# A change to a kernel

A Trainium2 kernel in raw Bass. Each change is traced through the code before it is run; then its result is given, and at the end why.

## The inputs

The reference program's inputs, by name, type and shape:

~~~text
x: float32 [4, 128, 64, 64]
L0_conv_w1: float32 [64, 128]
L0_conv_b1: float32 [64]
L0_conv_a1: float32 []
L0_conv_w2: float32 [64, 128]
L0_conv_b2: float32 [64]
L0_conv_a2: float32 []
L0_conv_wa: float32 [128, 128]
L0_conv_ba: float32 [128]
L0_conv_aa: float32 []
L1_attn_W1: float32 [256, 16]
L1_attn_b1: float32 [16]
L1_attn_w2: float32 [16, 1]
L1_attn_b2: float32 [1]
L1_ffn_gate_w: float32 [64, 128]
L1_ffn_gate_b: float32 [64]
L1_ffn_weight1: float32 [64, 129, 512]
L1_ffn_weight2: float32 [64, 513, 128]
~~~

## The kernel

This version passes the check below. Parts that the changes do not touch are left out, as marked.

~~~python
import concourse.bass as bass
from concourse import mybir
from contextlib import ExitStack
BATCH, CH, TOK = 4, 128, 4096
HALF = CH // 2
CHUNK = 512
NCH = TOK // CHUNK
BLK = 128
NBLK = TOK // BLK
PER = CHUNK // BLK
AH = 16
KEYS = CH // AH
UNITS = 4
EXP, HID, OUT = 64, 512, 128
GRP = EXP // 4
PAIR = 2
PPC = NBLK // PAIR
PAIRS = NCH * PPC
SKIP = 2
GN_EPS, LN_EPS, DEN_EPS = 1e-5, 1e-5, 1e-10
_COLS = [("ident", 128), ("gmat", 128), ("tri", 128), ("w12", 128), ("wa", 128), ("gw", 64), ("w1a", 128),
         ("w1b", 8 * 128), ("w2k", 4 * 32), ("ba", 128), ("b12", 1), ("a12", 1), ("b1", 1), ("b2", 1),
# ... lines 23 to 27 left out
NPACK = _n
def blocks_before(c):
    return PER * c * (c + 1) // 2
NB = blocks_before(NCH)
class Block:
    def __init__(self, n, c, jb, diag, first, last):
        self.n, self.c, self.jb, self.diag, self.first, self.last = n, c, jb, diag, first, last
        self.off = 0 if diag is None else BLK * diag
        self.par = self.ring = None
def each_block(eng, emit):
    prev = None
    for c in range(NCH):
        n0, full = blocks_before(c), PER * c
        def blk(jb, ring, diag=None):
            x = Block(n0 + jb, c, jb, diag, isinstance(jb, int) and jb == 0, diag == PER - 1)
            x.par, x.ring = ring % 2, ring
            return x
# ... lines 45 to 60 left out
def hybrid_kernel(nc, x, pack, sel, wg, b1all, b2all, out, y2_dram, p_dram, eo_dram):
    f32, bf16 = mybir.dt.float32, mybir.dt.bfloat16
    ALU = mybir.AluOpType
    ACT = mybir.ActivationFunctionType
    AXX = mybir.AxisListType.X
    mm = nc.tensor.matmul
    ctx = ExitStack()
    with ctx:
        def sb(name, shape):
            return ctx.enter_context(nc.sbuf_tensor(name, shape, f32))
        def sem(name):
            return ctx.enter_context(nc.semaphore(name))
        PK = sb("packed", [128, NPACK])
        X = sb("residual", [128, TOK])
        XN = sb("normed_channels", [128, TOK])
        E1 = sb("e1_and_minus_max", [HALF + 1, TOK])
        E2 = sb("e2", [HALF, TOK])
        VT = sb("asm_tokens", [128, NBLK, 128])
        XT = sb("normed_tokens", [128, NBLK, 128])
        F = sb("query_part", [128, TOK])
        SA = sb("conv_prob_sums", [128, TOK])
        S = sb("tanh_slots", [128, UNITS, 4, CHUNK])
        PROB = sb("conv_probs", [128, 2, PAIR, CHUNK])
        E2R = sb("e2_and_ones_ring", [HALF + 1, PER, PAIR * BLK])
        VR = sb("asm_ring", [128, PER, PAIR * 128])
        EB = sb("exp_scores", [128, 2, CHUNK])
        DS = sb("exp_sums", [128, 2, CHUNK])
        ACCS = sb("context_copy", [128, CHUNK])
        RD = sb("recip_denominator", [128, CHUNK])
        B = sb("key_part", [128, TOK // KEYS])
        BR = sb("key_part_ring", [128, PER, CH // KEYS])
        XR = sb("value_ring", [128, PER, 128])
        ONES = sb("ones", [128, 128])
        M1 = sb("row_max_all", [128, NBLK])
        NM = sb("rows", [NBLK, 128])
        ST = sb("stats", [128, NBLK, 6])
        MV = sb("mean_var", [128, NBLK, 2])
        RS = sb("rstd", [128, NBLK])
        SM = sb("small", [128, 16])
        PL = sb("pooled", [128, EXP, BATCH])
        T1 = sb("tmp_low", [128, CHUNK])
        T2 = sb("tmp_high", [128, CHUNK])
        TOP = M1[0:EXP, 0:8]
        MX = T1[:, 0:4 * NBLK].rearrange("p (i h) -> p i h", h=4)
        flat = S[:, :, :, :].rearrange("p a b c -> p (a b c)")
        CA = XN[:, :]
# ... lines 107 to 110 left out
        PT = flat[:, 0:NBLK * EXP].rearrange("p (k e) -> p k e", e=EXP)
        LOG, REM, SELP = E1[0:EXP, :], E2[0:EXP, :], F[0:EXP, :]
        WG = [SA[:, :], XN[:, :]]
        W1G = [w[:, 0:2048].rearrange("p (e h) -> p e h", e=4) for w in WG]
        W2G = [w[:, 2048:4096].rearrange("p (e c o) -> p e c o", e=4, c=4) for w in WG]
        SELB = XC2[0:EXP, 2048:4096]
        B1A = PROB[0:EXP, 0, 0, :]
        B2A = PROB[0:EXP, 0, 1, 0:OUT]
        HS = X[:, 0:HID]
        HT = X[:, 1024:1536].rearrange("p (c m) -> p c m", c=4)
        ES = VT[:, 0:GRP, :]
        EO = XT[0:EXP, 0:BATCH, :]
        YF = [F[:, :], flat[:, 0:TOK]]
        PF = [E1[0:EXP, :], E2[0:EXP, :]]
        PS = ctx.enter_context(nc.psum_tensor("ps", [128, 8, 512], f32))
        ACC, DEN, PVB = PS[:, 4, :], PS[:, 5, :], PS[:, 6, :]
        def pk(k, rows=128):
            a, z = _AT[k]
            return PK[0:rows, a:z]
        w1b = pk("w1b").rearrange("p (r m) -> p r m", r=KEYS)
        w2k = pk("w2k").rearrange("p (k m) -> p k m", k=4)
        s_const = sem("consts_loaded")
        s_ones = sem("ones_set")
        s_x = sem("x_to_norm_loaded")
        s_xr = sem("x_residual_loaded")
# ... lines 136 to 151 left out
        s_mxq = sem("max_scores_ready")
        s_mxd = sem("max_scores_used")
        s_m1 = sem("row_max_ready")
        s_nm = sem("minus_max_ready")
        s_nmr = sem("minus_max_row_loaded")
        s_cz = sem("conv_sums_cleared")
        s_cr = sem("conv_rings_ready")
        s_qk = sem("conv_scores_ready")
# ... lines 160 to 166 left out
        s_cm = sem("conv_scaled")
        s_cx = sem("conv_residual_added")
        s_xt = sem("tokens_ready")
        s_kr = sem("query_and_key_parts_ready")
# ... lines 171 to 202 left out
        SECTIONS = {
# ... lines 204 to 208 left out
        def uses(section, step, i):
            n = 0
            for name, count in SECTIONS[section]:
                if name == step:
                    break
                n += count + (count == 1 and name not in ("den", "row"))
            n += i
            lone, at = [], 0
            for name, count in SECTIONS[section]:
                at += count
                if count == 1 and name not in ("den", "row"):
                    lone.append(at)
                    at += 1
            return n % 2, sum(1 for k in range(n % 2, n, 2) if k not in lone)
        def total(*sections):
            return [sum(TOTALS[k][p] for k in sections) for p in range(2)]
        TOTALS = {}
# ... lines 226 to 230 left out
        PRO, ITER = total("prep", "fin"), total("ln", "prep", "gate", "fin")
        def before(section, b, p):
            first = isinstance(b, int) and b == 0
            if section == "prep":
                return 0 if first else (b - 1) * ITER[p] + PRO[p] + total("ln")[p]
            if section == "fin":
                return total("prep")[p] if first else (b - 1) * ITER[p] + PRO[p] + total("ln", "prep", "gate")[p]
            n = b * ITER[p] + PRO[p]
            if section == "gate":
                last = isinstance(b, int) and b == BATCH - 1
                n = n + (total("ln") if last else total("ln", "prep"))[p]
            return n
        def bank(section, step, i=0):
            return PS[:, 6 + uses(section, step, i)[0], :]
        def used(section, step, i=0):
            return s_wf[uses(section, step, i)[0]]
        def written(section, step, i=0):
            return s_wr[uses(section, step, i)[0]]
        def bank_ready(eng, section, b, step, i=0):
            p, n = uses(section, step, i)
            eng.wait_ge(s_wr[p], before(section, b, p) + n + 1)
        def bank_free(eng, section, b, step, i=0, alone=False):
            p, n = uses(section, step, i)
            (wait_alone if alone else wait)(eng, s_wf[p], before(section, b, p) + n + 1)
        def bank_read(eng, section, b, step, i=0):
            p, n = uses(section, step, i)
            eng.wait_ge(s_wf[p], before(section, b, p) + n + 2)
        def wait(eng, sm, value):
            eng.wait_ge(sm, value)
        def wait_alone(eng, sm, value):
            eng.wait_ge(sm, value)
            eng.sem_inc(s_alone, 1)
        def schedule(eng, prep, conv_alone, finalize, norm, attend, gate):
            prep(0)
# ... lines 265 to 275 left out
        def beside(cur):
            if cur is None or cur.c < SKIP or (cur.c == NCH - 1 and cur.diag is not None):
                return None
            return cur.n - blocks_before(SKIP)
        def alone_pairs(eng, emit):
            for u in range(PER):
                emit(u, u, u == 0)
            with eng.Fori(1, PAIRS // PER) as h:
                for u in range(PER):
                    emit(PER * h + u, u, False)
        def cols(p):
            if isinstance(p, int):
                return p // PPC * CHUNK, p % PPC * (PAIR * BLK)
            return (p // PPC) * CHUNK, (p % PPC) * (PAIR * BLK)
        block = ctx.enter_context(nc.Block())
        @block.sync
        def _(sp):
            sp.dma_start(PK[:, :], pack).then_inc(s_const, 16)
            def prep(b):
                if not isinstance(b, int):
                    wait_alone(sp, s_kr, b)
                sp.dma_start(XN[:, :], rows(x, b)).then_inc(s_x, 16)
                sp.wait_ge(s_nm, b + 1)
                sp.dma_start(E1[HALF:HALF + 1, :], NM[:, :]).then_inc(s_nmr, 16)
            def rows(dram, b):
                return dram[b] if isinstance(b, int) else dram[bass.ds(b, 1), :, :].rearrange("a c t -> (a c) t")
            def conv_alone():
                pass
            def finalize(b):
                if not isinstance(b, int):
                    wait_alone(sp, s_y2, 16 * b)
                    wait_alone(sp, s_lv, 2 * b)
                sp.dma_start(X[:, :], rows(x, b)).then_inc(s_xr, 16)
                sp.wait_ge(s_rr, b + 1)
                sp.dma_start(E1[HALF:HALF + 1, :], NM[:, :]).then_inc(s_rrl, 16)
            def norm(b):
                pass
            def attend(b, conv):
                wait_alone(sp, s_dx, (b + 1) * NCH)
                sp.dma_start(rows(y2_dram, b), X[:, :]).then_inc(s_y2, 16)
            def gate(b):
                wait_alone(sp, s_sp, b + 1)
                sp.dma_start(rows(p_dram, b), SELP).then_inc(s_p, 16)
            def load_experts(g):
                sp.dma_start(WG[g % 2], wg[g]).then_inc(s_w[g % 2], 16)
            def attend_last(b, conv):
                if not conv:
                    sp.wait_ge(s_cx, NCH * BATCH)
                    sp.wait_ge(s_kr, BATCH)
                    load_experts(0)
                    load_experts(1)
                attend(b, conv)
            schedule(sp, prep, conv_alone, finalize, norm, attend_last, gate)
            sp.wait_ge(s_pl, BATCH)
            sp.dma_start(SELB, sel).then_inc(s_ec, 16)
            sp.dma_start(B1A, b1all).then_inc(s_ec, 16)
            sp.dma_start(B2A, b2all).then_inc(s_ec, 16)
            def load_final(b):
                sp.dma_start(YF[b % 2], y2_dram[b]).then_inc(s_fl[b % 2], 16)
                sp.dma_start(PF[b % 2], p_dram[b]).then_inc(s_fl[b % 2], 16)
            for g in range(2, GRP):
                if g == GRP - 1:
                    sp.wait_ge(s_y2, BATCH * 16)
                    sp.wait_ge(s_p, BATCH * 16)
                    load_final(0)
                    load_final(1)
                sp.wait_ge(s_wu, g - 1)
                load_experts(g)
            sp.wait_ge(s_oc, GRP)
            eo_v = eo_dram.rearrange("b (g q) o -> q b g o", q=4)
            for q in range(4):
                sp.dma_start(eo_v[q], ES[32 * q:32 * q + BATCH, :, :]).then_inc(s_eo, 16)
            sp.wait_ge(s_eo, 64)
            sp.dma_start(EO, eo_dram.rearrange("b e o -> e b o")).then_inc(s_eol, 16)
            for b in range(1, BATCH):
                sp.wait_ge(s_fa, NCH * b)
                sp.dma_start(out[b - 1], YF[(b - 1) % 2]).then_inc(s_out[(b - 1) % 2], 16)
                if b + 1 < BATCH:
                    sp.wait_ge(s_out[(b + 1) % 2], 16)
                    load_final(b + 1)
            sp.wait_ge(s_fa, NCH * BATCH)
            sp.dma_start(out[BATCH - 1], YF[(BATCH - 1) % 2]).then_inc(s_out[(BATCH - 1) % 2], 16)
            sp.wait_ge(s_out[0], 32)
            sp.wait_ge(s_out[1], 32)
        @block.gpsimd
        def _(pool):
            pool.memset(ONES[:, :], 1.0).then_inc(s_ones, 1)
            pool.wait_ge(s_ones, 1)
            pool.memset(E2R[HALF:HALF + 1, :, :], 1.0).then_inc(s_ones, 1)
            pool.sem_inc(s_wf[0], 1)
            pool.sem_inc(s_wf[1], 1)
            pool.sem_inc(s_pv, 4)
            pool.sem_inc(s_ps, 2)
            for s_one in (s_pe, s_ca, s_da, s_dd, s_sum):
                pool.sem_inc(s_one, 1)
            pool.sem_inc(s_tu, UNITS)
            pool.sem_inc(s_ep, 4)
            pool.sem_inc(s_es, 2)
            def prep(b):
                wait_alone(pool, s_m1, b + 1)
                if not (isinstance(b, int) and b == 0):
                    wait_alone(pool, s_cx, b * NCH)
                pool.memset(CA, 0.0).then_inc(s_cz, 1)
                pool.memset(SA[:, :], 0.0).then_inc(s_cz, 1)
                pool.wait_ge(s_cz, 2 * b + 2)
            def conv_sum(b, p, slot):
                pool.wait_ge(s_pe, b * PAIRS + p + 2)
                pool.wait_ge(s_ps, b * PAIRS + p + 2)
                pool.tensor_tensor(T2[:, :], PROB[:, slot % 2, 0, :], PROB[:, slot % 2, 1, :], ALU.add).then_inc(s_pt1, 1)
                pool.wait_ge(s_pt1, b * PAIRS + p + 1)
                sc = SA[:, bass.ds(cols(p)[0], CHUNK)]
                pool.tensor_tensor(sc, sc, T2[:, :], ALU.add).then_inc(s_ps, 1)
            def conv_alone():
                def pair(p, slot, first):
                    if not first:
                        conv_sum(0, p - 1, (slot - 1) % PER)
                alone_pairs(pool, pair)
                conv_sum(0, PAIRS - 1, 3)
            def finalize(b):
                pass
            def norm(b):
                pass
            def attend(b, conv):
                pool.wait_ge(s_kr, b + 1)
                def step(cur, prev):
                    if cur is not None:
                        n = b * NB + cur.n
                        wait_alone(pool, s_ep, n + 1)
                        pool.tensor_copy(XR[:, cur.ring, :],
                                         XT[:, bass.ds(cur.jb, 1), :].rearrange("p a c -> p (a c)")).then_inc(s_vr, 1)
                    if prev is not None:
                        m = b * NB + prev.n
                        if prev.diag is None:
                            pool.wait_ge(s_ex, m + 1)
                        else:
                            pool.wait_ge(s_mk, b * NBLK + PER * prev.c + prev.diag + 1)
                        w = CHUNK - prev.off
                        dst = DS[:, prev.c % 2, prev.off:CHUNK]
                        if prev.first:
                            wait_alone(pool, s_es, m + 2)
                            pool.tensor_copy(dst, EB[:, prev.par, 0:w]).then_inc(s_es, 1)
                        else:
                            pool.wait_ge(s_es, m + 2)
                            pool.tensor_tensor(dst, dst, EB[:, prev.par, 0:w], ALU.add).then_inc(s_es, 1)
                        q = beside(prev) if conv else None
                        if q is not None:
                            conv_sum(b + 1, q, prev.ring)
                each_block(pool, step)
            def gate(b):
                pass
            schedule(pool, prep, conv_alone, finalize, norm, attend, gate)
        @block.scalar
        def _(act):
            def conv_exp(b, p, slot, banks):
                act.wait_ge(s_qk, b * PAIRS + p + 1)
                act.wait_ge(s_pv, b * PAIRS + p + 3)
                act.wait_ge(s_ps, b * PAIRS + p + 1)
                nc.scalar.activation(PROB[:, slot % 2], PS[:, banks:banks + PAIR, :], ACT.Exp).then_inc(s_pe, 1)
            def prep(b):
                act.wait_ge(s_gv, b + 1)
                nc.scalar.activation(SM[:, 4:5], SM[:, 3:4], ACT.Sqrt).then_inc(s_gd, 1)
                act.wait_ge(s_ea, b + 1)
                nc.scalar.copy(E1P[0:HALF, :], E1[0:HALF, :]).then_inc(s_eh, 1)
                nc.scalar.copy(E2H[0:HALF, :], E2[:, :]).then_inc(s_eh, 1)
                nc.scalar.copy(E2H[HALF:, :], E2[:, :]).then_inc(s_eh, 1)
            def conv_alone():
                alone_pairs(act, lambda p, slot, first: conv_exp(0, p, slot, 2 - 2 * (slot % 2)))
            def finalize(b):
                pass
            def layer_norm(section, b, j, dst):
                act.wait_ge(s_lv, 2 * b + 1 + j)
                nc.scalar.activation(RS[:, :], RS[:, :], ACT.Sqrt).then_inc(s_ld, 1)
                for ch in range(NCH):
                    bank_ready(act, section, b, "c", ch)
                    nc.scalar.copy(dst[:, CHUNK * ch:CHUNK * ch + CHUNK], bank(section, "c", ch)).then_inc(used(section, "c", ch), 1)
            def norm(b):
                layer_norm("ln", b, 0, XN)
                for ch in range(NCH):
                    bank_ready(act, "ln", b, "f", ch)
                    nc.scalar.activation(F[:, CHUNK * ch:CHUNK * ch + CHUNK], bank("ln", "f", ch), ACT.Identity,
                                         bias=pk("b1")).then_inc(used("ln", "f", ch), 1)
                bank_ready(act, "ln", b, "b")
                nc.scalar.copy(B[:, :], bank("ln", "b")).then_inc(used("ln", "b"), 1)
            def attend(b, conv):
                def finish(prev):
                    m = b * NB + prev.n
                    w = CHUNK - prev.off
                    act.wait_ge(s_tu, UNITS * m + 2 * UNITS)
                    act.wait_ge(s_ep, m + 3)
                    act.wait_ge(s_es, m + 1)
                    nc.scalar.activation(EB[:, prev.par, 0:w], PS[:, prev.par, 0:w], ACT.Exp,
                                         bias=pk("b2")).then_inc(s_ex, 1)
                def step(cur, prev):
                    for k in range(UNITS if cur is not None else 0):
                        n = b * NB + cur.n
                        w = CHUNK - cur.off
                        act.wait_ge(s_sum, UNITS * n + k + 2)
                        nc.scalar.activation(S[:, k, :, 0:w], S[:, k, :, 0:w], ACT.Tanh).then_inc(s_th, 1)
                        if k == 1 and prev is not None:
                            finish(prev)
                    if cur is None:
                        finish(prev)
                    p = beside(cur) if conv else None
                    if p is not None:
                        conv_exp(b + 1, p, cur.ring, 2)
                each_block(act, step)
            def gate(b):
                layer_norm("gate", b, 1, XC2)
                act.wait_ge(s_lx, b + 1)
                nc.scalar.activation(LOG, LOG, ACT.Exp, bias=SM[0:EXP, 5:6], accum_out=SM[0:EXP, 6:7]).then_inc(s_le, 1)
            schedule(act, prep, conv_alone, finalize, norm, attend, gate)
            for g in range(GRP):
                act.wait_ge(s_h, g + 1)
                if g >= 1:
                    act.wait_ge(s_ht, g)
                nc.scalar.activation(HS, PS[:, g % 2, :], ACT.Gelu).then_inc(s_g, 1)
        @block.tensor
        def _(pe):
            pe.wait_ge(s_const, 16)
            pe.wait_ge(s_ones, 2)
            def transposes(section, b, step, ch, src):
                bank_free(pe, section, b, step, ch)
                for u in range(PER):
                    last = nc.tensor.transpose(bank(section, step, ch)[:, BLK * u:BLK * u + BLK], src(PER * ch + u), pk("ident"))
                last.then_inc(written(section, step, ch), 1)
            def prep(b):
                pe.wait_ge(s_chst, b + 1)
                bank_free(pe, "prep", b, "gn", 0)
                mm(bank("prep", "gn", 0)[:, 0:1], pk("gmat"), MV[:, 0, 0:1], start=True, stop=True).then_inc(written("prep", "gn", 0), 1)
                pe.wait_ge(s_chsq, b + 1)
                bank_free(pe, "prep", b, "gn", 1)
                mm(bank("prep", "gn", 1)[:, 0:1], pk("gmat"), SM[:, 2:3], start=True, stop=True).then_inc(written("prep", "gn", 1), 1)
                pe.wait_ge(s_xn, b + 1)
                for ch in range(NCH):
                    i = 2 * ch
                    bank_free(pe, "prep", b, "e", i)
                    mm(bank("prep", "e", i), pk("w12"), XN[:, CHUNK * ch:CHUNK * ch + CHUNK], start=True, stop=True)\
                        .then_inc(written("prep", "e", i), 1)
                    bank_free(pe, "prep", b, "e", i + 1)
                    for u in range(PER):
                        t = CHUNK * ch + BLK * u
                        last = mm(bank("prep", "e", i + 1)[:, BLK * u:BLK * u + BLK], XN[:, t:t + BLK], pk("wa"), start=True, stop=True)
                    last.then_inc(written("prep", "e", i + 1), 1)
                wait_alone(pe, s_em, b + 1)
                with pe.Fori(0, 4) as h:
                    for ib in range(NBLK):
                        if ib >= 4:
                            wait_alone(pe, s_mxd, b * (4 * NBLK) + h * NBLK + (ib - 3))
                        for u in range(2):
                            for e2 in (E2H, E2M):
                                last = mm(PS[:, 2 * (ib % 4) + u, :], E1P[:, BLK * ib:BLK * ib + BLK],
                                          e2[:, bass.ds(h * 1024 + 512 * u, 512)], start=(e2 is E2H), stop=(e2 is E2M))
                        last.then_inc(s_mxq, 1)
                    wait_alone(pe, s_mxd, b * (4 * NBLK) + h * NBLK + NBLK)
                pe.wait_ge(s_m1, b + 1)
                bank_free(pe, "prep", b, "max")
                nc.tensor.transpose(bank("prep", "max")[0:NBLK, 0:128], M1[:, :], pk("ident")).then_inc(written("prep", "max"), 1)
            def scores(b, p, slot, banks):
                pe.wait_ge(s_cr, b * PAIRS + p + 1)
                if banks == 2 and not (isinstance(b, int) and b == 0):
                    wait_alone(pe, s_pe, b * PAIRS + p + 1)
                elif not (isinstance(p, int) and p < 1):
                    wait_alone(pe, s_pe, p)
                qc = cols(p)[0]
                for u in range(PAIR):
                    last = mm(PS[:, banks + u, :], E2R[:, slot, BLK * u:BLK * u + BLK], E1[:, bass.ds(qc, CHUNK)],
                              start=True, stop=True)
                last.then_inc(s_qk, 1)
            def values(b, p, slot):
                pe.wait_ge(s_pe, b * PAIRS + p + 2)
                pe.wait_ge(s_ca, b * PAIRS + p + 1)
                for u in range(PAIR):
                    last = mm(PVB, VR[:, slot, BLK * u:BLK * u + BLK], PROB[:, slot % 2, u, :],
                              start=(u == 0), stop=(u == PAIR - 1))
                last.then_inc(s_pv, 1)
            def conv_alone():
                pe.wait_ge(s_nmr, 16)
                def pair(p, slot, first):
                    scores(0, p, slot, 2 - 2 * (slot % 2))
                    if not first:
                        values(0, p - 1, (slot - 1) % PER)
                alone_pairs(pe, pair)
                values(0, PAIRS - 1, 3)
            def finalize(b):
                pe.wait_ge(s_ps, b * PAIRS + PAIRS + 2)
                pe.wait_ge(s_ca, b * PAIRS + PAIRS + 1)
                bank_free(pe, "fin", b, "den")
                for i in range(NBLK):
                    last = mm(bank("fin", "den")[:, i:i + 1], SA[:, BLK * i:BLK * i + BLK], ONES[:, 0:1], start=True, stop=True)
                last.then_inc(written("fin", "den"), 1)
                bank_read(pe, "fin", b, "den")
                bank_free(pe, "fin", b, "row")
                nc.tensor.transpose(bank("fin", "row")[0:NBLK, 0:128], M1[:, :], pk("ident")).then_inc(written("fin", "row"), 1)
                pe.wait_ge(s_rrl, 16 * b + 16)
                for ch in range(NCH):
                    bank_free(pe, "fin", b, "bc", ch)
                    mm(bank("fin", "bc", ch), ONES[HALF:HALF + 1, :], E1[HALF:HALF + 1, CHUNK * ch:CHUNK * ch + CHUNK],
                       start=True, stop=True).then_inc(written("fin", "bc", ch), 1)
            def norm(b):
                for ch in range(NCH):
                    pe.wait_ge(s_cx, NCH * b + ch + 1)
                    transposes("ln", b, "t", ch, lambda i: X[:, BLK * i:BLK * i + BLK])
                for ch in range(NCH):
                    pe.wait_ge(s_xt, 2 * b * NBLK + PER * (ch + 1))
                    transposes("ln", b, "c", ch, lambda i: XT[:, i, :])
                for ch in range(NCH):
                    bank_free(pe, "ln", b, "f", ch)
                    mm(bank("ln", "f", ch), pk("w1a"), XN[:, CHUNK * ch:CHUNK * ch + CHUNK], start=True, stop=True)\
                        .then_inc(written("ln", "f", ch), 1)
                bank_free(pe, "ln", b, "b")
                for r in range(KEYS):
                    last = mm(bank("ln", "b"), w1b[:, r, :], XN[:, r:TOK:KEYS], start=(r == 0), stop=(r == KEYS - 1))
                last.then_inc(written("ln", "b"), 1)
            def attend(b, conv):
                def finish(prev):
                    m = b * NB + prev.n
                    w = CHUNK - prev.off
                    if prev.diag is None:
                        pe.wait_ge(s_ex, m + 1)
                    else:
                        pe.wait_ge(s_mk, b * NBLK + PER * prev.c + prev.diag + 1)
                    pe.wait_ge(s_vr, m + 1)
                    if prev.first:
                        pe.wait_ge(s_da, b * NCH + prev.c + 1)
                    mm(ACC[:, prev.off:CHUNK], XR[:, prev.ring, :], EB[:, prev.par, 0:w],
                       start=prev.first, stop=True, skip_group_check=True).then_inc(s_ep, 1)
                    if prev.last:
                        pe.wait_ge(s_es, m + 3)
                        pe.wait_ge(s_dd, b * NCH + prev.c + 1)
                        mm(DEN, ONES[:, :], DS[:, prev.c % 2, :], start=True, stop=True).then_inc(s_dc, 1)
                def step(cur, prev):
                    if cur is None:
                        finish(prev)
                        return
                    p = beside(cur) if conv else None
                    p1 = beside(prev) if conv and prev is not None else None
                    if p1 is not None:
                        values(b + 1, p1, prev.ring)
                    n = b * NB + cur.n
                    w = CHUNK - cur.off
                    for k in range(UNITS):
# ... lines 617 to 620 left out
                        last.then_inc(s_tu, 1)
                        if k == 1 and p is not None:
                            scores(b + 1, p, cur.ring, 2)
                        if k == 2 and prev is not None:
                            finish(prev)
                if conv:
                    pe.wait_ge(s_nmr, 16 * b + 32)
                each_block(pe, step)
            def gate(b):
# ... lines 630 to 632 left out
                for ch in range(NCH):
                    pe.wait_ge(s_xt, (2 * b + 1) * NBLK + PER * (ch + 1))
                    transposes("gate", b, "c", ch, lambda i: XT[:, i, :])
                for ch in range(NCH):
# ... lines 637 to 648 left out
                bank_free(pe, "gate", b, "pl")
                for i in range(NBLK):
                    last = mm(bank("gate", "pl")[:, 0:EXP], XT[:, i, :], PT[:, i, :], start=(i == 0), stop=(i == NBLK - 1))
                last.then_inc(written("gate", "pl"), 1)
            schedule(pe, prep, conv_alone, finalize, norm, attend, gate)
            pe.wait_ge(s_pl, BATCH)
            pe.wait_ge(s_ec, 48)
            def up(g):
                pe.wait_ge(s_w[g % 2], 16 * (g // 2 + 1))
                if g >= 2:
                    pe.wait_ge(s_g, g - 1)
                mm(PS[:, g % 2, :], SELB[:, 128 * g:128 * g + 128], B1A, start=True, stop=True, skip_group_check=True)
                for q in range(4):
                    last = mm(PS[32 * q:32 * q + BATCH, g % 2, :], PL[:, 4 * g + q, :], W1G[g % 2][:, q, :],
                              start=False, stop=True, skip_group_check=True)
                last.then_inc(s_h, 1)
# ... lines 665 to 696 left out
        def _(dve):
            v = nc.vector
            STEPS = {"prep": 35, "fin": 1, "norm": 17, "attend": 16, "gate": 22}
            at = {}
            def steps_before(section, b):
                pro = STEPS["prep"] + STEPS["fin"]
                it = sum(STEPS.values())
                upto = {"norm": [], "prep": ["norm"], "attend": ["norm", "prep"], "gate": ["norm", "prep", "attend"],
                        "fin": ["norm", "prep", "attend", "gate"]}[section]
                if section in ("prep", "fin"):
                    if isinstance(b, int) and b == 0:
                        return 0 if section == "prep" else STEPS["prep"]
                    b = b - 1
                elif isinstance(b, int) and b == BATCH - 1:
                    upto = [k for k in upto if k != "prep"]
                return b * it + (pro + sum(STEPS[k] for k in upto))
            def linker(section, b):
                start = steps_before(section, b)
                at[section] = 0
                def link(ins, alone=False):
                    at[section] += 1
                    ins.then_inc(s_v, 1)
                    (wait_alone if alone else wait)(dve, s_v, start + at[section])
                return link
            def prep(b):
                link = linker("prep", b)
                dve.wait_ge(s_x, 16 * b + 16)
                for ch in range(NCH):
                    last = v.bn_stats(ST[:, ch, :], XN[:, CHUNK * ch:CHUNK * ch + CHUNK])
                link(last, alone=True)
                v.bn_aggr(MV[:, 0, :], ST[:, 0:NCH, :]).then_inc(s_chst, 1)
                bank_ready(dve, "prep", b, "gn", 0)
                v.tensor_copy(SM[:, 0:1], bank("prep", "gn", 0)[:, 0:1]).then_inc(used("prep", "gn", 0), 1)
                bank_read(dve, "prep", b, "gn", 0)
                link(v.tensor_tensor(SM[:, 1:2], MV[:, 0, 0:1], SM[:, 0:1], ALU.subtract))
                v.scalar_tensor_tensor(SM[:, 2:3], SM[:, 1:2], SM[:, 1:2], MV[:, 0, 1:2], ALU.mult, ALU.add).then_inc(s_chsq, 1)
                bank_ready(dve, "prep", b, "gn", 1)
                v.tensor_copy(SM[:, 7:8], bank("prep", "gn", 1)[:, 0:1]).then_inc(used("prep", "gn", 1), 1)
                bank_read(dve, "prep", b, "gn", 1)
                v.tensor_scalar(SM[:, 3:4], SM[:, 7:8], GN_EPS, None, ALU.add).then_inc(s_gv, 1)
                dve.wait_ge(s_gd, b + 1)
                link(v.reciprocal(SM[:, 5:6], SM[:, 4:5]))
                v.tensor_scalar(XN[:, :], XN[:, :], SM[:, 0:1], SM[:, 5:6], ALU.subtract, ALU.mult).then_inc(s_xn, 1)
                for ch in range(NCH):
                    i, t = 2 * ch, slice(CHUNK * ch, CHUNK * ch + CHUNK)
                    bank_ready(dve, "prep", b, "e", i)
                    y = bank("prep", "e", i)
                    link(v.tensor_scalar(T1[:, :], y, pk("b12"), 0.0, ALU.add, ALU.min))
                    v.tensor_scalar(T2[:, :], y, pk("b12"), 0.0, ALU.add, ALU.max).then_inc(used("prep", "e", i), 1)
                    bank_read(dve, "prep", b, "e", i)
                    v.scalar_tensor_tensor(E1[0:HALF, t], T1[0:HALF, :], pk("a12")[0:HALF], T2[0:HALF, :], ALU.mult, ALU.add)
                    link(v.scalar_tensor_tensor(E2[:, t], T1[HALF:, :], pk("a12")[HALF:], T2[HALF:, :], ALU.mult, ALU.add))
                    bank_ready(dve, "prep", b, "e", i + 1)
                    y = bank("prep", "e", i + 1).rearrange("p (u c) -> p u c", u=PER)
                    t1, t2 = (z[:, :].rearrange("p (u c) -> p u c", u=PER) for z in (T1, T2))
                    v.tensor_tensor(t2, y, pk("ba")[:, None, :].to_broadcast([128, PER, 128]), ALU.add)\
                        .then_inc(used("prep", "e", i + 1), 1)
                    bank_read(dve, "prep", b, "e", i + 1)
                    link(v.tensor_scalar(t1, t2, 0.0, pk("aa"), ALU.min, ALU.mult))
                    last = v.scalar_tensor_tensor(VT[:, PER * ch:PER * ch + PER, :], t2, 0.0, t1, ALU.max, ALU.add)
                    if ch < NCH - 1:
                        link(last)
                last.then_inc(s_ea, 1)
                dve.wait_ge(s_eh, 3 * b + 1)
                v.tensor_tensor(E1P[HALF:, :], E1[0:HALF, :], E1P[0:HALF, :], ALU.subtract)
                dve.wait_ge(s_eh, 3 * b + 2)
                v.tensor_tensor(E2M[0:HALF, :], E2[:, :], E2H[0:HALF, :], ALU.subtract)
                dve.wait_ge(s_eh, 3 * b + 3)
                v.tensor_tensor(E2M[HALF:, :], E2[:, :], E2H[0:HALF, :], ALU.subtract).then_inc(s_em, 1)
                with dve.Fori(0, 4) as h:
                    for ib in range(NBLK):
                        dve.wait_ge(s_mxq, b * (4 * NBLK) + h * NBLK + (ib + 1))
                        v.tensor_reduce(MX[:, ib, bass.ds(h, 1)], PS[:, 2 * (ib % 4):2 * (ib % 4) + 2, :]
                                        .rearrange("p u n -> p (u n)"), AXX, ALU.max).then_inc(s_mxd, 1)
                dve.wait_ge(s_mxd, b * (4 * NBLK) + 4 * NBLK)
                v.tensor_reduce(M1[:, :], MX[:, :, :], AXX, ALU.max).then_inc(s_m1, 1)
                bank_ready(dve, "prep", b, "max")
                link(v.tensor_scalar(NM[:, :], bank("prep", "max")[0:NBLK, 0:128], -1.0, None, ALU.mult))
                dve.sem_inc(s_nm, 1)
                dve.sem_inc(used("prep", "max"), 1)
                assert at["prep"] == STEPS["prep"], at
            def rings(b, p, slot):
                wait_alone(dve, s_pv, b * PAIRS + p + 1)
                kc = cols(p)[1]
                v.tensor_copy(E2R[0:HALF, slot, :], E2[:, bass.ds(kc, PAIR * BLK)])
                v.tensor_copy(VR[:, slot, :], XC2[:, bass.ds(kc, PAIR * BLK)]).then_inc(s_cr, 1)
            def conv_add(b, p):
                dve.wait_ge(s_pv, b * PAIRS + p + 5)
                dve.wait_ge(s_ca, b * PAIRS + p + 1)
                cc = CA[:, bass.ds(cols(p)[0], CHUNK)]
                v.tensor_tensor(cc, cc, PVB, ALU.add).then_inc(s_ca, 1)
            def conv_alone():
                dve.wait_ge(s_cz, 2)
                def pair(p, slot, first):
                    rings(0, p, slot)
                    if not first:
                        conv_add(0, p - 1)
                alone_pairs(dve, pair)
                conv_add(0, PAIRS - 1)
            def finalize(b):
                link = linker("fin", b)
                bank_ready(dve, "fin", b, "den")
                v.reciprocal(M1[:, :], bank("fin", "den")[:, 0:NBLK]).then_inc(used("fin", "den"), 1)
                bank_ready(dve, "fin", b, "row")
                link(v.tensor_copy(NM[:, :], bank("fin", "row")[0:NBLK, 0:128]))
                dve.sem_inc(s_rr, 1)
                dve.sem_inc(used("fin", "row"), 1)
                dve.wait_ge(s_xr, 16 * b + 16)
                for ch in range(NCH):
                    t = slice(CHUNK * ch, CHUNK * ch + CHUNK)
                    bank_ready(dve, "fin", b, "bc", ch)
                    v.tensor_tensor(CA[:, t], CA[:, t], bank("fin", "bc", ch), ALU.mult).then_inc(used("fin", "bc", ch), 1)
                    bank_read(dve, "fin", b, "bc", ch)
                    v.tensor_tensor(X[:, t], X[:, t], CA[:, t], ALU.add).then_inc(s_cx, 1)
                assert at["fin"] == STEPS["fin"], at
            def layer_norm(section, b, j, link):
                for ch in range(NCH):
                    bank_ready(dve, section, b, "t", ch)
                    y = bank(section, "t", ch)
                    for u in range(PER):
                        last = v.bn_stats(ST[:, PER * ch + u, :], y[:, BLK * u:BLK * u + BLK])
                    link(last)
                    v.tensor_copy(XT[:, PER * ch:PER * ch + PER, :],
                                  y.rearrange("p (u c) -> p u c", u=PER)).then_inc(used(section, "t", ch), 1)
                    for u in range(PER):
                        last = v.bn_aggr(MV[:, PER * ch + u, :], ST[:, PER * ch + u, :])
                    link(last)
                bank_read(dve, section, b, "t", NCH - 2)
                bank_read(dve, section, b, "t", NCH - 1)
                v.tensor_scalar(RS[:, :], MV[:, :, 1], LN_EPS, None, ALU.add).then_inc(s_lv, 1)
                dve.wait_ge(s_ld, 2 * b + 1 + j)
                link(v.reciprocal(RS[:, :], RS[:, :]))
                for i in range(NBLK):
                    v.tensor_scalar(XT[:, i, :], XT[:, i, :], MV[:, i, 0:1], RS[:, i:i + 1], ALU.subtract, ALU.mult)\
                        .then_inc(s_xt, 1)
            def norm(b):
                link = linker("norm", b)
                dve.wait_ge(s_cx, (b + 1) * NCH)
                layer_norm("ln", b, 0, link)
                bank_read(dve, "ln", b, "f", NCH - 2)
                bank_read(dve, "ln", b, "f", NCH - 1)
                bank_read(dve, "ln", b, "b")
                dve.sem_inc(s_kr, 1)
                assert at["norm"] == STEPS["norm"], at
            def attend(b, conv):
                link = linker("attend", b)
                def normalize(c):
                    done = b * NCH + c
                    dve.wait_ge(s_dc, done + 1)
                    v.tensor_copy(ACCS[:, :], ACC).then_inc(s_da, 1)
                    v.tensor_scalar(RD[:, :], DEN, DEN_EPS, None, ALU.add).then_inc(s_dd, 1)
                    dve.wait_ge(s_da, done + 2)
                    dve.wait_ge(s_dd, done + 2)
                    link(v.reciprocal(RD[:, :], RD[:, :]))
                    link(v.tensor_tensor(T1[:, :], ACCS[:, :], RD[:, :], ALU.mult))
                    xc = X[:, CHUNK * c:CHUNK * c + CHUNK]
                    v.tensor_tensor(xc, xc, T1[:, :], ALU.add).then_inc(s_dx, 1)
                def step(cur, prev):
                    if cur is not None:
                        n = b * NB + cur.n
                        w = CHUNK - cur.off
                        q0 = CHUNK * cur.c + cur.off
                        if conv and beside(cur) is not None:
                            rings(b + 1, beside(cur), cur.ring)
                        if cur.ring == 0:
# ... lines 862 to 865 left out
                        for k in range(UNITS):
# ... lines 867 to 870 left out
                            last.then_inc(s_sum, 1)
                    if prev is not None and prev.diag is not None:
                        dve.wait_ge(s_ex, b * NB + prev.n + 1)
                        e = EB[:, prev.par, 0:BLK]
                        v.tensor_tensor(e, e, pk("tri"), ALU.mult).then_inc(s_mk, 1)
                    p = beside(prev) if conv and prev is not None else None
                    if p is not None:
                        conv_add(b + 1, p)
                    if prev is not None and prev.last:
                        normalize(prev.c)
                if conv:
                    dve.wait_ge(s_cz, 2 * b + 4)
                each_block(dve, step)
                dve.wait_ge(s_dx, (b + 1) * NCH)
                assert at["attend"] == STEPS["attend"], at
            def gate(b):
# ... lines 887 to 907 left out
                bank_read(dve, "gate", b, "p", 3)
                dve.sem_inc(s_pt, 4)
                bank_ready(dve, "gate", b, "pl")
                v.tensor_copy(PL[:, :, bass.ds(b, 1)], bank("gate", "pl")[:, 0:EXP][:, :, None]).then_inc(used("gate", "pl"), 1)
                bank_read(dve, "gate", b, "pl")
                dve.sem_inc(s_pl, 1)
                assert at["gate"] == STEPS["gate"], at
            dve.wait_ge(s_const, 16)
# ... lines 916 to 929 left out
def kernel(**inputs):
# ... lines 931 to 936 left out
    def put(name, value, rows=128):
        s, e = _AT[name]
        pack[0:rows, s:e] = value
# ... lines 940 to 946 left out
    put("w1a", np.tile(W1[0:128], (1, 8)))
# ... lines 948 to 958 left out
    put("b1", np.tile(a["L1_attn_b1"], 8)[:, None])
# ... lines 960 to 975 left out
    args = [nc.dram_tensor(f"in_{k}", v.shape, f32, kind="ExternalInput").ap() for k, v in arrays.items()]
    args.append(nc.dram_tensor("out_0", (BATCH, CH, TOK), f32, kind="ExternalOutput").ap())
    args.append(nc.dram_tensor("y2_scratch", (BATCH, CH, TOK), f32, kind="Internal").ap())
    args.append(nc.dram_tensor("p_scratch", (BATCH, EXP, TOK), f32, kind="Internal").ap())
    args.append(nc.dram_tensor("eo_scratch", (BATCH, EXP, OUT), f32, kind="Internal").ap())
# ... lines 981 to 984 left out
~~~

## The check

Each version is built for the chip and then run in the instruction-level simulator with its race detector on. The run must end, and the outputs must be finite and agree with the reference within bounds. A version can fail by a data race, a semaphore race, a deadlock, NaN or inf, wrong values, a read of memory that it has not written, or a refusal by the build. The simulator fills memory that was never written with NaN and refuses most reads of bytes that still belong to an earlier tile.

## Change 1, to the kernel above

~~~diff
--- before.py
+++ after.py
@@ -366,17 +366,18 @@
             pool.sem_inc(s_wf[1], 1)
             pool.sem_inc(s_pv, 4)
             pool.sem_inc(s_ps, 2)
+            pool.sem_inc(s_mxd, 4)
             for s_one in (s_pe, s_ca, s_da, s_dd, s_sum):
                 pool.sem_inc(s_one, 1)
             pool.sem_inc(s_tu, UNITS)
             pool.sem_inc(s_ep, 4)
             pool.sem_inc(s_es, 2)
             def prep(b):
-                wait_alone(pool, s_m1, b + 1)
                 if not (isinstance(b, int) and b == 0):
                     wait_alone(pool, s_cx, b * NCH)
+                pool.memset(SA[:, :], 0.0).then_inc(s_cz, 1)
+                wait_alone(pool, s_m1, b + 1)
                 pool.memset(CA, 0.0).then_inc(s_cz, 1)
-                pool.memset(SA[:, :], 0.0).then_inc(s_cz, 1)
                 pool.wait_ge(s_cz, 2 * b + 2)
             def conv_sum(b, p, slot):
                 pool.wait_ge(s_pe, b * PAIRS + p + 2)
@@ -519,14 +520,12 @@
                 wait_alone(pe, s_em, b + 1)
                 with pe.Fori(0, 4) as h:
                     for ib in range(NBLK):
-                        if ib >= 4:
-                            wait_alone(pe, s_mxd, b * (4 * NBLK) + h * NBLK + (ib - 3))
+                        wait_alone(pe, s_mxd, b * (4 * NBLK) + h * NBLK + ib + 1)
                         for u in range(2):
                             for e2 in (E2H, E2M):
                                 last = mm(PS[:, 2 * (ib % 4) + u, :], E1P[:, BLK * ib:BLK * ib + BLK],
                                           e2[:, bass.ds(h * 1024 + 512 * u, 512)], start=(e2 is E2H), stop=(e2 is E2M))
                         last.then_inc(s_mxq, 1)
-                    wait_alone(pe, s_mxd, b * (4 * NBLK) + h * NBLK + NBLK)
                 pe.wait_ge(s_m1, b + 1)
                 bank_free(pe, "prep", b, "max")
                 nc.tensor.transpose(bank("prep", "max")[0:NBLK, 0:128], M1[:, :], pk("ident")).then_inc(written("prep", "max"), 1)
@@ -768,7 +767,7 @@
                         dve.wait_ge(s_mxq, b * (4 * NBLK) + h * NBLK + (ib + 1))
                         v.tensor_reduce(MX[:, ib, bass.ds(h, 1)], PS[:, 2 * (ib % 4):2 * (ib % 4) + 2, :]
                                         .rearrange("p u n -> p (u n)"), AXX, ALU.max).then_inc(s_mxd, 1)
-                dve.wait_ge(s_mxd, b * (4 * NBLK) + 4 * NBLK)
+                dve.wait_ge(s_mxd, b * (4 * NBLK) + 4 * NBLK + 4)
                 v.tensor_reduce(M1[:, :], MX[:, :, :], AXX, ALU.max).then_inc(s_m1, 1)
                 bank_ready(dve, "prep", b, "max")
                 link(v.tensor_scalar(NM[:, :], bank("prep", "max")[0:NBLK, 0:128], -1.0, None, ALU.mult))
@@ -789,9 +788,10 @@
                 dve.wait_ge(s_cz, 2)
                 def pair(p, slot, first):
                     rings(0, p, slot)
-                    if not first:
-                        conv_add(0, p - 1)
+                    if not (isinstance(p, int) and p < 2):
+                        conv_add(0, p - 2)
                 alone_pairs(dve, pair)
+                conv_add(0, PAIRS - 2)
                 conv_add(0, PAIRS - 1)
             def finalize(b):
                 link = linker("fin", b)
~~~

### Trace

1. Hunks in order.
- Pool start: adds `pool.sem_inc(s_mxd, 4)`.
- Pool `prep`: the `SA` memset moves ahead of the `s_m1` wait, behind the `s_cx` wait; the `CA` memset (`CA = XN`) stays behind `s_m1`; `s_cz` still gains 2.
- PE max loop: one `s_mxd` wait per `ib`, end-of-trip wait removed; banks `2*(ib%4)+u`, so 0 to 7.
- DVE `prep`: final `s_mxd` wait raised by 4.
- DVE `conv_alone`: `conv_add` lags two pairs; touches `PVB` (bank 6), `CA`, `s_pv`, `s_ca`.

2. Is bank reuse in the max loop still guarded? Let g = 128b + 32h + ib. PE waits `s_mxd >= g+1`; the value is 4 plus finished reduces, so g-3 reduces are done, indices 0 to g-4, and g-4 is the last reader of the same banks. g=0 to 3 need 1 to 4, met by the seed; `s_em` precedes them as before. g=4 needs 5, reduce 0. g=32 (h=1, ib=0, banks 0 and 1) needs 33, reduces 0 to 28, and 28 read banks 0 and 1. g=127 needs 128, reduce 123. The only later incrementer is DVE's `tensor_reduce`. Closed by the new wait.

3. What went with the end-of-trip wait? At h=3 it held PE until all reduces ended. `pe.wait_ge(s_m1, b + 1)` follows, and `s_m1` comes from the reduce behind DVE's wait for 128b+132, which is the seed plus all 128(b+1) reduces: 132 for b=0. The transpose into bank 6 or 7 remains ordered after every reduce.

4. Is the earlier `SA` memset safe? For b=0 nothing printed touches `SA` earlier. For b≥1 the last reader is the PE `den` matmul in `finalize(b-1)`; `s_cx` reaching `b * NCH` lies behind `bank_ready(dve, "fin", b, "den")`. The last writer, `conv_sum`, is covered by `pe.wait_ge(s_ps, b * PAIRS + PAIRS + 2)` in the same chain. The definitions of `E1P`, `E2H`, `E2M` (lines 107 to 110) and most of `schedule` are left out, so an alias with `SA` cannot be decided. `s_cz` consumers wait for 2b+2, both memsets.

5. The `conv_add` lag. PAIRS = 8·16 = 128. Seeds: `s_pv` 4, `s_ca` 1, `s_pe` 1, `s_ps` 2. With b=0:
- `rings(p)` waits `s_pv >= p+1`, increments `s_cr`.
- `conv_add(q)` waits `s_pv >= q+5` (values(q) done), `s_ca >= q+1`, then lifts `s_ca` to q+2.
- `values(q)` waits `s_pe >= q+2` and `s_ca >= q+1`, so conv_add(q-1) is done.
- `scores(p)` waits `s_cr >= p+1` and `s_pe >= p`.
- `conv_exp(p)` waits `s_qk >= p+1`, `s_pv >= p+3` (values(p-2)), `s_ps >= p+1`.

6. Does the new order form a cycle? DVE: R0, R1, R2, A0, R3, A1, R4, A2. PE: S0, S1, V0, S2, V1, S3, V2.
- R0, R1, R2 need `s_pv` 1, 2, 3, met by the seed.
- S0, S1 run; exp0 gives `s_pe`=2; V0 needs `s_ca`≥1 and lifts `s_pv` to 5.
- A0 needs 5, runs, `s_ca`=2. S2 needs `s_cr`≥3, given by R2.
- V1 needs exp1 and `s_ca`≥2; `s_pv`=6. R3 needs 4. A1 needs 6, `s_ca`=3.
- S3 needs R3, issued before A1. V2 needs exp2 (`s_pv`≥5, conv_sum(0)) and `s_ca`≥3.
In general V(q) needs A(q-1), which sits behind R(q+1), which needs only V(q-3); A(q-1) needs V(q-1). Every edge points to an earlier values. No cycle forms.

7. Counts and tail. Static p=0, 1 are skipped; p=2, 3 give A0, A1. In the `Fori`, p = 4h+u is not an int, so A2 (p=4) to A125 (p=127) follow; A126 and A127 close. That is 128 adds, `s_ca` ends at 129, as `pe.wait_ge(s_ca, b * PAIRS + PAIRS + 1)` expects. A126 needs `s_pv`≥131; V126 needs `s_ca`≥127, from A125. V127 needs A126. `cols(p - 2)` at p=4 is `cols(2)`, non-negative; at p=16 it gives chunk 14//16 = 0, matching V14.

8. Does `PVB` stay exclusive? V(q) writes bank 6 after `s_ca >= q+1`; A(q) reads it after `s_pv >= q+5`; V(q+1) waits for A(q). Strict alternation holds. Ring slot p%4 is overwritten by R(p) after V(p-4), and S(p-4) is upstream of V(p-4) through exp. Successive adds into `CA` are chained by `dve.wait_ge(s_ca, b * PAIRS + p + 1)`.

9. Weighing. Counts agree and no cycle appears. The riskiest printed access is the PE write across an h boundary, closed by the `g+1` wait on the seeded `s_mxd`. The residual risk is the early `SA` memset against unprinted aliases. A pass is forecast.

Verdict before the run: it passes the check (chance of passing: 80 in 100).

### Result

The version failed with a data race.

~~~text
RaceCondition: Serialization hazard (Pool instruction with Q7 core 0 writing SBUF partitions 64-79 then Pool instruction with Q7 core 4 writing SBUF partitions 64-79): the earlier instruction is Pool instruction #6 and engine Pool is only synchronized with Pool instructions through #5 when the current instruction issues; two Q7 cores both reading, or both writing, the same 16 SBUF partitions at the same time can corrupt data and hang the Pool engine (seen on trn2 hardware). Make the Pool engine wait for the earlier instruction's completion before it issues the current one.
Earlier instruction:
I-181 :  PL Memset wait:S[ones_set]>=1 out=[dt.float32@e2_and_ones_ring_set+65536:[[1024, 1], [1, 1024]]] mode=Const constant=1065353216  update:S[ones_set]++1
Current instruction:
I-195 :  PL Memset out=[dt.float32@conv_prob_sums_set:[[4096, 128], [1, 4096]]] mode=Const constant=0  update:S[conv_sums_cleared]++1
~~~

## Trying a fix

The message says that Pool instruction #6, the `E2R[HALF:HALF + 1, :, :]` memset that waits for `ones_set` >= 1, may still run when the `SA` memset issues; Pool is synchronized only through #5. Q7 cores are counted from the operand's start partition. `E2R` starts at 64, so core 0 serves 64-79; `SA` starts at 0, so core 4 serves them. Formerly `wait_alone(pool, s_m1, b + 1)` stood before both large memsets. At b=0, `s_m1` lay behind PE work that follows `pe.wait_ge(s_ones, 2)`, so it covered #6. Moving the `SA` memset ahead removed that cover. A repair can make Pool wait for the second `s_ones` increment. One wait at the start suffices and keeps the early memset; the `SA` and `CA` memsets both start at partition 0 and share cores.

~~~diff
--- before.py
+++ after.py
@@ -363,4 +363,5 @@
             pool.wait_ge(s_ones, 1)
             pool.memset(E2R[HALF:HALF + 1, :, :], 1.0).then_inc(s_ones, 1)
+            pool.wait_ge(s_ones, 2)
             pool.sem_inc(s_wf[0], 1)
             pool.sem_inc(s_wf[1], 1)
~~~

The two memsets are the only printed sources of `s_ones`, so 2 means that #6 has finished before `SA` is cleared. The wait needs no other engine and adds no count, so it brings no deadlock. The main remaining risk is that one of the unprinted views `E1P`, `E2H` or `E2M` shares `SA`; the early memset would then race with the maximum stage. The printed counts of `s_mxd` and of the lagged adds agree, so a pass is likelier than not. Chance of passing: 69 in 100.

The patched version passed the check.

The check finds no race once Pool waits for both `s_ones` increments, and no alias of `SA` made the early memset fail; the patched version was not run on a chip. The patch cures the fault and keeps the whole change. It gives up only the overlap of the `E2R` memset with the seeding `sem_inc` lines. The wait could also stand at b=0 directly before the `SA` memset.

## Why change 1 failed

The deciding rule comes from the message: two Q7 cores must not both read, or both write, the same 16 partitions at once, even where the tensors share no bytes. The Trainium skill ("GPSIMD Engine Reference") says consecutive Pool instructions are no barrier between cores. Before the change, the `s_m1` wait protected the pair.

On trn2 such a meeting has been seen to corrupt data and hang the engine; whether the cores meet depends on timing.

The trace in hindsight. Step 4 reached the right line and closed it too early: "For b=0 nothing printed touches `SA` earlier." That holds for the bytes of `SA`. It assumed that only accesses to the same buffer matter, and it never looked at the memset's neighbour on Pool or at what the displaced `s_m1` wait had been ordering.

Step 9 called the PE write across an h boundary the riskiest printed access, while the fault lay in a printed Pool memset, and it placed the remaining risk on aliases of `SA`. The patched version keeps the early memset and passes. The counts in steps 2, 3 and 5 to 8 recount correctly, and the trace named no second fault.

To carry over. When a Pool instruction is moved ahead of a wait, find the Pool instructions that now precede it without a wait, on the first trip as well as on later ones. Where different Q7 cores would serve the same 16 partitions, check that Pool still waits for the earlier instruction's completion, directly or through another engine. Do this even for different tensors when both read, or both write, the same group of 16 partitions through different Q7 cores, as here, where the memsets start at partitions 64 and 0.
